# A change to a kernel

A Trainium2 kernel in Tile for eight cores. Each change is traced through the code before it is run; then its result is given, and at the end why.

## The inputs

From the reference program:

~~~python
kernel_name = 'mk_vit_tower_d1_tok_img1024_r4_1e751f'
~~~

The reference program's inputs, by name, type and shape, before any split over the cores:

~~~text
x: bfloat16 [2, 1, 1024, 256]
L0_tok_W1: bfloat16 [256, 128]
L0_tok_b1: bfloat16 [128]
L0_tok_W2: bfloat16 [128, 1]
L0_tok_b2: bfloat16 [1]
L0_attn_W_kv: bfloat16 [256, 64]
L0_attn_g_kv: bfloat16 [64]
L0_attn_W_kdec: bfloat16 [64, 256]
L0_attn_W_vdec: bfloat16 [64, 256]
L0_attn_W_q: bfloat16 [256, 128]
L0_attn_W_qdec: bfloat16 [128, 256]
L0_attn_W_krope: bfloat16 [256, 512]
L0_attn_W_qrope: bfloat16 [128, 512]
L0_attn_W_o: bfloat16 [256, 256]
L0_ffn_gate_weight: bfloat16 [8, 256]
L0_ffn_gate_up_proj: bfloat16 [8, 512, 256]
L0_ffn_down_proj: bfloat16 [8, 256, 256]
L0_ffn_similarity_matrix: bfloat16 [8, 8]
~~~

## The kernel

This version passes the check below. Parts that the changes do not touch are left out, as marked.

~~~python
import numpy as np
import concourse.bass as bass
from concourse import mybir
BF = mybir.dt.bfloat16
HF = mybir.dt.float16
F32 = mybir.dt.float32
U32 = mybir.dt.uint32
ALU = mybir.AluOpType
ACT = mybir.ActivationFunctionType
ENG = mybir.EngineType
AX = mybir.AxisListType
GROUPS = [list(range(8))]
def input_shard_spec():
    heads = ("core_b", "hbm")
    every = ("core_a", "core_b", "hbm")
    return {
        "x": ("core_a", None, None, None),
        "L0_attn_W_kdec": (None, heads),
        "L0_attn_W_vdec": (None, heads),
        "L0_attn_W_qdec": (None, heads),
        "L0_attn_W_krope": (None, heads),
        "L0_attn_W_qrope": (None, heads),
# ... lines 23 to 25 left out
def _rope_table():
    inv = 1.0 / 10000.0 ** (np.arange(0, 32, 2, dtype=np.float32) / 32)
    fr = np.outer(np.arange(1024, dtype=np.float32), inv)
    emb = np.concatenate([fr, fr], -1)
    cos = np.tile(np.cos(emb).T, (4, 1))
    sin = np.tile(np.sin(emb).T, (4, 1))
    return np.stack([cos, sin], 1).astype(np.float32)
def _pair_perms():
    p = np.zeros((128, 2, 2, 128), np.float32)
    for h in range(4):
        for d in range(32):
            dst = 64 * (h % 2) + d
            p[32 * h + d, h // 2, 0, dst] = 1.0
            if d < 16:
                p[32 * h + d + 16, h // 2, 1, dst] = -1.0
            else:
                p[32 * h + d - 16, h // 2, 1, dst] = 1.0
    return p.reshape(128, 512)
def drain(*gens):
    for g in gens:
        for _ in g:
            pass
def chain(*gens):
    for g in gens:
        yield from g
class Plan:
    RINGS = {"m": 2, "x": 1, "S": 2, "o": 1, "p": 4}
    LAT = 0.13
    def __init__(self):
        self.t = {}
        self.users = {}
    def add(self, name, eng, deps=(), fn=None, alloc=None, uses=(), at=0.0):
        assert name not in self.t, name
        deps = list(deps) + list(uses)
        self.t[name] = dict(eng=eng, deps=deps, fn=fn, alloc=alloc, uses=uses, at=at)
        if alloc:
            self.users.setdefault(name, []).append(name)
        for u in uses:
            self.users[u].append(name)
    def order(self):
        t = self.t
        succ = {n: [] for n in t}
        for n, v in t.items():
            for d in v["deps"]:
                succ[d].append(n)
        level = {}
        for n in reversed(list(t)):
            level[n] = min(t[n]["eng"].values()) + max([level[m] + self.LAT for m in succ[n]], default=0.0)
        end, free, rings, out = {}, {}, {k: [] for k in self.RINGS}, []
        on = {}
        todo = dict.fromkeys(t)
        def ring_free(k):
            held = rings[k]
            if len(held) < self.RINGS[k]:
                return 0.0
            us = self.users[held[-self.RINGS[k]]]
            return max(end[u] for u in us) + self.LAT if all(u in end for u in us) else None
        while todo:
            cand = []
            for n in todo:
                v = t[n]
                if any(d not in end for d in v["deps"]):
                    continue
                base, bank = v["at"], None
                if v["alloc"]:
                    opts = [(f, k) for k in v["alloc"] if (f := ring_free(k)) is not None]
                    if not opts:
                        continue
                    f, bank = min(opts, key=lambda o: o[0])
                    base = max(base, f)
                best = None
                for e, d in v["eng"].items():
                    st = max([base, free.get(e, 0.0)] + [end[x] + (0.0 if on[x] == e == "P" else self.LAT) for x in v["deps"]])
                    if best is None or st + d < best[0] + best[1]:
                        best = (st, d, e)
                cand.append((best[0], -level[n], n, best, bank))
            assert cand, ("stuck", list(todo)[:20], rings)
            first = min(c[0] for c in cand)
            st, _, n, (_, d, e), bank = min((c for c in cand if c[0] <= first + 0.02), key=lambda c: c[1])
            del todo[n]
            end[n], on[n] = st + d, e
            free[e] = st + d
            if bank:
                rings[bank].append(n)
            out.append((st, n, e, bank))
        self.end = end
        return out
    def emit(self):
        for _, n, e, bank in self.order():
            if self.t[n]["fn"]:
                self.t[n]["fn"](e, bank)
def kernel(tc, ins, outs):
    import ml_dtypes
    nc = tc.nc
    out = outs[0]
    x = ins["x"]
    SC = float(48.0 ** -0.5)
    eye = np.eye(128, dtype=np.float32)
    blk = np.kron(np.eye(2), np.ones((64, 64))).astype(np.float32)
    tri = -1.0e30 * np.tril(np.ones((128, 128), np.float32), -1)
    cb_d = nc.inline_tensor(np.concatenate([eye, blk, tri], 1).astype(ml_dtypes.bfloat16), name="consts_bf")
    ch_d = nc.inline_tensor(np.concatenate([eye, _pair_perms()], 1).astype(np.float16), name="consts_h")
    cs_d = nc.inline_tensor(_rope_table().astype(np.float16), name="rope_cs")
    cf = np.concatenate([eye, np.tile(np.arange(8, dtype=np.float32), (128, 1))], 1)
    cf_d = nc.inline_tensor(cf.astype(np.float32), name="consts_f32")
    bm = np.zeros((2, 128, 2), np.float32)
    bm[0, :, 0] = 1.0
    bm[1, :, 1] = 1.0
    bm_d = nc.inline_tensor(bm, name="batch_mask")
    with (
        tc.sbuf_pool(name="cst", bufs=1) as cst,
        tc.sbuf_pool(name="per", bufs=1) as per,
        tc.sbuf_pool(name="wrk", bufs=2) as wrk,
        tc.sbuf_pool(name="pp", bufs=4) as pp,
        tc.psum_pool(name="ps_s", bufs=2) as ps_s,
        tc.psum_pool(name="ps_o", bufs=1) as ps_o,
        tc.psum_pool(name="ps_m", bufs=2) as ps_m,
        tc.psum_pool(name="ps_x", bufs=1) as ps_x,
    ):
        def mtile(shape, dt=F32):
            return ps_m.tile(shape, dt, name="m", tag="m")
        def xtile(shape, dt=F32):
            return ps_x.tile(shape, dt, name="x", tag="x")
        def stile():
            return ps_s.tile([128, 2, 512], F32, name="s", tag="s")
        nc.scalar.preload_act_table_set("natural_log_exp_and_others")
        xs = [per.tile([128, 4, 256], BF, name=f"xs{c}") for c in range(2)]
        def load_x(c, lo, n, eng):
            r0 = c * 512 + lo * 128
            eng.dma_start(out=xs[c][:, lo:lo + n, :],
                          in_=x[0, 0, r0:r0 + 128 * n, :].rearrange("(t p) d -> p t d", p=128))
        load_x(0, 0, 2, nc.sync)
        cht = cst.tile([128, 640], HF, name="cht")
        nc.scalar.dma_start(out=cht[:], in_=ch_d[:, :])
        cbt = cst.tile([128, 384], BF, name="cbt")
        load_x(0, 2, 2, nc.sync)
        idb, blkones, trim = cbt[:, 0:128], cbt[:, 128:256], cbt[:, 256:384]
        idh = cht[:, 0:128]
        perm = cht[:, 128:640].rearrange("p (a b m) -> p a b m", a=2, b=2)
        w_q = cst.tile([128, 2, 128], BF, name="w_q")
        nc.scalar.dma_start(out=w_q[:], in_=ins["L0_attn_W_q"][:, :].rearrange("(k p) f -> p k f", p=128))
        w_kv = cst.tile([128, 2, 64], BF, name="w_kv")
        nc.sync.dma_start(out=w_kv[:], in_=ins["L0_attn_W_kv"][:, :].rearrange("(k p) f -> p k f", p=128))
        w_kr = cst.tile([128, 2, 128], BF, name="w_kr")
        nc.scalar.dma_start(out=w_kr[:], in_=ins["L0_attn_W_krope"][:, :].rearrange("(k p) f -> p k f", p=128))
        w_qr = cst.tile([128, 128], BF, name="w_qr")
        nc.sync.dma_start(out=w_qr[:], in_=ins["L0_attn_W_qrope"][:, :])
        cs = [cst.tile([128, 2, 512], HF, name=f"cs{c}") for c in range(2)]
        nc.scalar.dma_start(out=cs[0][:], in_=cs_d[:, :, 0:512])
        nc.sync.dma_start(out=cbt[:], in_=cb_d[:, :])
        w_kd0 = cst.tile([64, 64], BF, name="w_kd0")
        nc.gpsimd.dma_start(out=w_kd0[:], in_=ins["L0_attn_W_kdec"][:, :])
        w_qd0 = cst.tile([128, 64], BF, name="w_qd0")
        nc.gpsimd.dma_start(out=w_qd0[:], in_=ins["L0_attn_W_qdec"][:, :])
        gkv0 = cst.tile([128, 1], BF, name="gkv0")
        for hf in range(2):
            nc.gpsimd.dma_start(out=gkv0[64 * hf:64 * hf + 64, :], in_=ins["L0_attn_g_kv"][:].rearrange("(p o) -> p o", o=1))
        w_vd = cst.tile([64, 64], BF, name="w_vd")
        nc.gpsimd.dma_start(out=w_vd[:], in_=ins["L0_attn_W_vdec"][:, :])
        load_x(1, 0, 4, nc.sync)
        nc.sync.dma_start(out=cs[1][:], in_=cs_d[:, :, 512:1024])
        wgu = per.tile([128, 4, 256], BF, name="wgu")
        nc.sync.dma_start(out=wgu[:], in_=ins["L0_ffn_gate_up_proj"][0].rearrange("(t p) h -> p t h", p=128))
        wdn = per.tile([128, 2, 256], BF, name="wdn")
        nc.sync.dma_start(out=wdn[:], in_=ins["L0_ffn_down_proj"][0].rearrange("(t p) f -> p t f", p=128))
        gw = cst.tile([8, 256], BF, name="gw")
        nc.sync.dma_start(out=gw[:], in_=ins["L0_ffn_gate_weight"][:, :])
        pid = nc.sync.partition_id()
        bmask = cst.tile([128, 2], F32, name="bmask")
        nc.sync.dma_start(out=bmask[:], in_=bm_d[bass.ds(pid // 4, 1), :, :].rearrange("o p b -> (o p) b"))
        w_o = cst.tile([128, 2, 256], BF, name="w_o")
        nc.sync.dma_start(out=w_o[:], in_=ins["L0_attn_W_o"][:, :].rearrange("(k p) f -> p k f", p=128))
        xres = []
        for c in range(2):
            t = per.tile([128, 256], BF, name=f"xres{c}")
            nc.sync.dma_start(out=t[:], in_=x[0, 0, bass.ds((pid % 4) * 128 + c * 512, 128), :])
            xres.append(t)
        cft = cst.tile([128, 136], F32, name="cft")
        nc.sync.dma_start(out=cft[:], in_=cf_d[:, :])
        idf, iota8 = cft[:, 0:128], cft[:, 128:136]
        sim0 = cst.tile([8, 8], BF, name="sim0")
        nc.sync.dma_start(out=sim0[:], in_=ins["L0_ffn_similarity_matrix"][:, :])
        w_kd = cst.tile([64, 2, 2, 64], BF, name="w_kd")
        w_qd = cst.tile([128, 2, 2, 64], BF, name="w_qd")
        V = [per.tile([128, 4, 4, 17], HF, name=f"V{c}") for c in range(2)]
        KH = [per.tile([128, 4, 512], HF, name=f"KH{c}") for c in range(2)]
        zb = cst.tile([128, 512], BF, name="zb")
# ... lines 213 to 217 left out
        eps5 = cst.tile([128, 1], F32, name="eps5")
        nc.vector.memset(eps5[:], 1e-5)
        eps6 = cst.tile([128, 1], F32, name="eps6")
        nc.vector.memset(eps6[:], 1e-6)
        ones_f = cst.tile([128, 128], F32, name="ones_f")
        nc.vector.memset(ones_f[:], 1.0)
        e_base = cst.tile([128, 8], F32, name="e_base")
        nc.gpsimd.memset(e_base[:], float(np.e))
        mhalf = cst.tile([128, 2], F32, name="mhalf")
# ... lines 227 to 231 left out
        gkv = cst.tile([128, 1], F32, name="gkv")
# ... lines 233 to 235 left out
        wall = per.tile([128, 8, 1536], BF, name="wall")
        gateT = cst.tile([128, 2, 8], F32, name="gateT")
        gsum = cst.tile([128, 8], F32, name="gsum")
        idm = cst.tile([128, 2, 128], BF, name="idm")
        K1 = cst.tile([8, 8], F32, name="K1")
        K2 = cst.tile([8, 8], F32, name="K2")
        mine = per.tile([128, 1536], BF, name="wmine")
        def plan_experts(pl):
            tps = {}
            def et(n):
                tp = tps[n] = mtile([128, 512], BF)
                for t in range(4):
                    if n < 2:
                        src = wgu[:, t, 128 * n:128 * n + 128]
                    else:
                        src = wdn[:, t % 2, 128 * (t // 2):128 * (t // 2) + 128]
                    nc.tensor.transpose(tp[:, 128 * t:128 * t + 128], src, idb)
            def spread_wall(e, b):
                with tc.collective(replica_groups=GROUPS, shared_outs=[wall[:]], sems=1) as cc:
                    (sem,) = cc.sems
                    inc = cc.remote_dma_broadcast_einops(wall[:], mine[:], remote_sem=sem, repeat="R p f -> S p R f")
                    cc.wait_inc(sem, inc, acquire=[wall[:]])
# ... lines 258 to 262 left out
            def gt():
                tps["g"] = mtile([128, 2, 8], BF)
                for k in range(2):
                    nc.tensor.transpose(tps["g"][:, k, :], gw[:, 128 * k:128 * k + 128], idb[0:8, 0:8])
            def gate_ev():
                nc.vector.tensor_copy(gateT[:], tps["g"][:])
                for b in range(2):
                    nc.gpsimd.tensor_scalar(idm[:, b, :], idb, bmask[:, b:b + 1], None, op0=ALU.mult)
            def gp():
                tps["s"] = mtile([128, 8])
                for k in range(2):
                    nc.tensor.matmul(tps["s"][:], lhsT=ones_f[:], rhs=gateT[:, k, :], start=(k == 0), stop=(k == 1))
# ... lines 275 to 278 left out
        def gate_sum(gp):
            nc.vector.tensor_scalar(gsum[:], gp[:], -1.0, None, op0=ALU.mult)
            simf = cst.tile([8, 8], F32, name="simf")
            nc.gpsimd.tensor_copy(simf[:], sim0[:])
            nc.gpsimd.tensor_scalar(K1[:], simf[:], 0.7, None, op0=ALU.is_ge)
            nc.gpsimd.tensor_tensor(K1[:], K1[:], simf[:], op=ALU.mult)
            noti = cst.tile([8, 8], F32, name="noti")
            nc.gpsimd.tensor_scalar(noti[:], idf[0:8, 0:8], -1.0, 1.0, op0=ALU.mult, op1=ALU.add)
            nc.gpsimd.tensor_tensor(K1[:], K1[:], noti[:], op=ALU.mult)
            nc.gpsimd.tensor_scalar(noti[:], idf[0:8, 0:8], 1.0e30, None, op0=ALU.mult)
            nc.gpsimd.tensor_tensor(K1[:], K1[:], noti[:], op=ALU.add)
            nc.gpsimd.tensor_scalar(K2[:], idf[0:8, 0:8], 0.1, None, op0=ALU.mult)
        QP = [[per.tile([128, 512], HF, name=f"QP{c}{hp}") for hp in range(2)] for c in range(2)]
        def warm(n, cols=512):
            t = ps_o.tile([128, 512], F32, name="o", tag="o")
            for _ in range(n):
                nc.tensor.matmul(t[:, 0:cols], lhsT=zb[:, 0:128], rhs=zb[:, 0:cols], start=True, stop=True)
        class PhaseA:
            def __init__(self, c):
                self.c = c
                self.pr = {}
                for nm, shp, dt in (("st", [128, 4, 6], F32), ("mv", [128, 4, 2], F32), ("lv", [128, 4], F32),
                                    ("rs", [128, 4], F32), ("xn", [128, 4, 256], HF), ("xnT", [128, 2, 512], HF)):
                    setattr(self, nm, wrk.tile(shp, dt, name=nm))
            def stat(self, t):
                nc.vector.bn_stats(self.st[:, t, :], xs[self.c][:, t, :])
                nc.vector.bn_aggr(self.mv[:, t, :], self.st[:, t, :])
            def stats(self, hf):
                for t in (2 * hf, 2 * hf + 1):
                    self.stat(t)
            def rstd(self, hf, n=2):
                ts = slice(2 * hf, 2 * hf + n)
                nc.scalar.activation(self.lv[:, ts], self.mv[:, ts, 1], ACT.Ln, bias=eps5[:])
                nc.scalar.activation(self.rs[:, ts], self.lv[:, ts], ACT.Exp, scale=-0.5)
            def norm(self, hf, eng):
                for tt in (2 * hf, 2 * hf + 1):
                    eng.tensor_scalar(self.xn[:, tt, :], xs[self.c][:, tt, :], self.mv[:, tt, 0:1],
                                            self.rs[:, tt:tt + 1], op0=ALU.subtract, op1=ALU.mult)
            def trans_mm(self, hf):
                self.tp = getattr(self, "tp", {})
                tp = self.tp[hf] = mtile([128, 2, 256], HF)
                for t in range(2):
                    for k in range(2):
                        nc.tensor.transpose(tp[:, k, 128 * t:128 * t + 128],
                                            self.xn[:, 2 * hf + t, 128 * k:128 * k + 128], idh)
            def trans_ev(self, hf, act):
                (nc.scalar.copy if act else nc.vector.tensor_copy)(self.xnT[:, :, 256 * hf:256 * hf + 256], self.tp[hf][:])
            def qc_mm(self, dst):
                self.qcp = dst
                for k in range(2):
                    nc.tensor.matmul(self.qcp, lhsT=w_q[:, k, :], rhs=self.xnT[:, k, :], start=(k == 0), stop=(k == 1))
            def qc_ev(self, act):
                self.qc = wrk.tile([128, 512], HF, name="qc")
                (nc.scalar.copy if act else nc.vector.tensor_copy)(self.qc[:], self.qcp)
            def kv_mm(self):
                self.kvp = xtile([128, 256])
                for hf in range(2):
                    for k in range(2):
                        nc.tensor.matmul(self.kvp[64 * hf:64 * hf + 64, :], lhsT=w_kv[:, k, :],
                                         rhs=self.xnT[:, k, 256 * hf:256 * hf + 256], start=(k == 0), stop=(k == 1))
            def kv_sq(self):
                self.sq = wrk.tile([128, 256], BF, name="sq")
                nc.scalar.activation(self.sq[:], self.kvp[:], ACT.Square)
            def ss_mm(self, dst):
                self.ssp = dst
                nc.tensor.matmul(dst, lhsT=blkones, rhs=self.sq[:], start=True, stop=True)
            def kv_rms(self):
                lkv = wrk.tile([128, 256], F32, name="lkv")
                nc.scalar.activation(lkv[:], self.ssp, ACT.Ln, scale=1.0 / 64, bias=eps6[:])
                self.rkv = wrk.tile([128, 256], F32, name="rkv")
                nc.scalar.activation(self.rkv[:], lkv[:], ACT.Exp, scale=-0.5)
            def kv_norm(self):
                self.kvn = wrk.tile([64, 512], HF, name="kvn")
                for hf in range(2):
                    hs = slice(64 * hf, 64 * hf + 64)
                    nc.vector.scalar_tensor_tensor(self.kvn[:, 256 * hf:256 * hf + 256], self.kvp[hs, :],
                                                   gkv[hs, 0:1], self.rkv[hs, :], op0=ALU.mult, op1=ALU.mult)
            def rope_mm(self, name, a=None):
                a = mtile([128, 512])[:] if a is None else a
                ops = [(w_qr[:], self.qc[:])] if name == "q" else [(w_kr[:, k, :], self.xnT[:, k, :]) for k in range(2)]
                for i, (w, r) in enumerate(ops):
                    nc.tensor.matmul(a, lhsT=w, rhs=r, start=(i == 0), stop=(i == len(ops) - 1))
                setattr(self, "a" + name, a)
            def rope_t(self, name):
                t = wrk.tile([128, 2, 512], HF, name="t" + name)
                nc.vector.tensor_tensor(t[:], getattr(self, "a" + name).unsqueeze(1).broadcast_to([128, 2, 512]),
                                        cs[self.c][:], op=ALU.mult)
                setattr(self, "t" + name, t)
            def perms(self, name, hp, dst=None):
                t = getattr(self, "t" + name)
                pr = self.pr[name, hp] = mtile([128, 512])[:] if dst is None else dst
                for s in range(2):
                    nc.tensor.matmul(pr, lhsT=perm[:, hp, s, :], rhs=t[:, s, :], start=(s == 0), stop=False)
            def content(self, name, hp):
                wc = (w_qd if name == "q" else w_kd)[:, hp].rearrange("p b s -> p (b s)")
                rc = (self.qc if name == "q" else self.kvn)[:]
                nc.tensor.matmul(self.pr[name, hp], lhsT=wc, rhs=rc, start=False, stop=True)
            def pair_mm(self, name, hp, dst=None):
                self.perms(name, hp, dst)
                self.content(name, hp)
            def pair_ev(self, name, hp, act):
                pr = self.pr[name, hp]
                if name == "q":
                    (nc.scalar.copy if act else nc.vector.tensor_copy)(QP[self.c][hp][:], pr)
                else:
                    for hh in range(2):
                        self.k_ev(hp, hh, act)
            def k_ev(self, hp, hh, act):
                hs = slice(64 * hh, 64 * hh + 64)
                (nc.scalar.copy if act else nc.vector.tensor_copy)(KH[self.c][hs, 2 * hp + hh, :],
                                                                   self.pr["k", hp][hs, :])
            def vals_mm(self, vp):
                self.vp = vp
                for t in range(4):
                    nc.tensor.matmul(vp[:, t, :], lhsT=self.kvn[:, 128 * t:128 * t + 128], rhs=w_vd[:], start=True, stop=True)
            def vals_ev(self, act):
                (nc.scalar.copy if act else nc.vector.tensor_copy)(
                    V[self.c][:, :, :, 0:16], self.vp.rearrange("p t (h s) -> p t h s", h=4))
        def bank(k):
            return stile()[:, 0, :] if k == "S" else (xtile if k == "x" else mtile)([128, 512])[:]
        def plan_a(pl, c, X):
# ... lines 400 to 402 left out
            for t in range(4):
                add(n("st") + str(t), {"D": 0.47}, at=arrive[t // 2], fn=lambda e, b, t=t: X.stat(t))
            for hf in range(2):
                h = str(hf)
                add(n("rs") + h, {"A": 0.45}, [n("st") + str(2 * hf), n("st") + str(2 * hf + 1)], lambda e, b, hf=hf: X.rstd(hf))
                add(n("nm") + h, {"D": 0.52}, [n("rs") + h], lambda e, b, hf=hf: X.norm(hf, nc.vector))
                add(n("tr") + h, {"P": 0.26}, [n("nm") + h], lambda e, b, hf=hf: X.trans_mm(hf), alloc="m")
                add(n("xe") + h, {"D": 0.33, "A": 0.48}, fn=lambda e, b, hf=hf: X.trans_ev(hf, e == "A"), uses=[n("tr") + h])
            xe = [n("xe") + "0", n("xe") + "1"]
            any_ = ("m", "S") if c == 0 else ("m",)
            add(n("rk"), {"P": 0.53}, xe, lambda e, b: X.rope_mm("k", bank(b)), alloc=any_)
            add(n("kv"), {"P": 0.40}, xe, lambda e, b: X.kv_mm(), alloc="x")
            add(n("qc"), {"P": 0.53}, xe, lambda e, b: X.qc_mm(bank(b)), alloc=any_)
            add(n("tk"), {"D": 1.14}, fn=lambda e, b: X.rope_t("k"), uses=[n("rk")], at=15.5)
            add(n("qv"), {"A": 0.48, "D": 0.60}, fn=lambda e, b: X.qc_ev(e == "A"), uses=[n("qc")])
            add(n("sq"), {"A": 0.27}, fn=lambda e, b: X.kv_sq(), uses=[n("kv")])
            add(n("ss"), {"P": 0.13}, [n("sq")], lambda e, b: X.ss_mm(bank(b)[:, 0:256]), alloc=any_)
            add(n("rq"), {"P": 0.26}, [n("qv")], lambda e, b: X.rope_mm("q", bank(b)), alloc=any_)
            add(n("rm"), {"A": 0.82}, fn=lambda e, b: X.kv_rms(), uses=[n("ss")])
            add(n("tq"), {"D": 1.14}, fn=lambda e, b: X.rope_t("q"), uses=[n("rq")])
            add(n("kn"), {"D": 0.80}, [n("rm")], lambda e, b: X.kv_norm(), uses=[n("kv")])
            for hp in range(2):
                h = str(hp)
                add(n("pq") + h, {"P": 0.79}, [n("tq")], lambda e, b, hp=hp: X.pair_mm("q", hp, bank(b)), alloc=any_)
                add(n("eq") + h, {"A": 0.48, "D": 0.60}, fn=lambda e, b, hp=hp: X.pair_ev("q", hp, e == "A"), uses=[n("pq") + h])
                add(n("pk") + h, {"P": 0.79}, [n("tk"), n("kn")], lambda e, b, hp=hp: X.pair_mm("k", hp, bank(b)), alloc=any_)
                add(n("ek") + h, {"A": 0.96, "D": 1.20}, fn=lambda e, b, hp=hp: X.pair_ev("k", hp, e == "A"), uses=[n("pk") + h])
            add(n("va"), {"P": 0.20}, [n("kn")], lambda e, b: X.vals_mm(bank(b)[:, 0:256].rearrange("p (t f) -> p t f", t=4)), alloc=any_)
            add(n("ve"), {"A": 0.26, "D": 0.33}, fn=lambda e, b: X.vals_ev(e == "A"), uses=[n("va")])
        oh1 = [per.tile([128, 9], F32, name=f"oh{g}") for g in range(2)]
        rcv = [per.tile([128, 8, 64], HF, name=f"rcv{c}") for c in range(2)]
        class Attn:
            def __init__(self, c):
                self.c = c
                self.nk = 4 * (c + 1)
                self.units = [(i, hp) for b in range(c + 1) for hp in range(2) for i in range(4 * b, 4 * b + 4)]
                self.ss, self.p, self.o = {}, {}, None
            def off(self, u):
                i = self.units[u][0]
                return 128 * (i % 4) if i // 4 == self.c else 0
            def scores(self, u):
                c = self.c
                i, hp = self.units[u]
                ci, ti, off = i // 4, i % 4, self.off(u)
                s = self.ss[u] = stile()
                for hh in range(2):
                    diag = ci == c
                    if diag:
                        nc.tensor.matmul(s[:, hh, off:off + 128], lhsT=idb, rhs=trim, start=True, stop=False,
                                         skip_group_check=True)
                    nc.tensor.matmul(s[:, hh, off:512], lhsT=KH[ci][:, 2 * hp + hh, 128 * ti:128 * ti + 128],
                                     rhs=QP[c][hp][:, off:512], start=not diag, stop=True, skip_group_check=True)
            def exp(self, u):
                off = self.off(u)
                p = self.p[u] = pp.tile([128, 2, 512], BF, name="p", tag="p")
                nc.scalar.activation(p[:, :, off:512], self.ss.pop(u)[:, :, off:512], ACT.Exp, scale=SC)
            def pv(self, u):
                i, hp = self.units[u]
                ci, ti = i // 4, i % 4
                if u == 0:
                    self.o = ps_o.tile([128, 16, 17], F32, name="o", tag="o")
                    attn_o[self.c] = self.o
                p = self.p.pop(u)
                for qt in range(self.off(u) // 128, 4):
                    for hh in range(2):
                        h = 2 * hp + hh
                        nc.tensor.matmul(self.o[:, 4 * qt + h, :], lhsT=p[:, hh, 128 * qt:128 * qt + 128],
                                         rhs=V[ci][:, ti, h, :], start=(u == 0 and qt == 0 and hh == 0),
                                         stop=(i == self.nk - 1), skip_group_check=True)
            def run(self):
                for u in range(len(self.units)):
                    self.scores(u)
                    self.exp(u)
                    self.pv(u)
            def plan(self, pl):
                c = self.c
                n = lambda s, u: f"{s}{c}_{u}"
                for u, (i, hp) in enumerate(self.units):
                    ci = i // 4
                    w = 512 - self.off(u)
                    deps = [f"eq{c}{hp}", f"ek{ci}{hp}"]
                    pl.add(n("sc", u), {"P": 0.00052 * (2 * w + (256 if ci == c else 0))}, deps,
                           lambda e, b, u=u: self.scores(u), alloc="S")
                    prev = [n("ex", u - 1)] if u else ([f"ex0_7"] if c else [])
                    pl.add(n("ex", u), {"A": 0.07 + 0.00081 * 2 * w}, prev, lambda e, b, u=u: self.exp(u), alloc="p",
                           uses=[n("sc", u)])
                    more = dict(alloc="o") if u == 0 else dict()
                    pl.add(n("pv", u), {"P": 0.025 * 2 * (w // 128)}, [f"ve{ci}"], lambda e, b, u=u: self.pv(u),
                           uses=[n("ex", u)] + ([n("pv", 0)] if u else []), **more)
        attn_o, attn_den = {}, {}
        def health(c):
            ok = wrk.tile([128, 16], F32, name="ok")
            nc.vector.tensor_scalar(ok[:], attn_den[c], 1e-18, None, op0=ALU.is_ge)
            nc.vector.scalar_tensor_tensor(ok[:], attn_den[c], 1e18, ok[:], op0=ALU.is_le, op1=ALU.mult)
            nc.vector.reduce_sum(oh1[c][:, 8:9], ok[:], axis=AX.X)
        snd = [per.tile([128, 8, 64], HF, name=f"snd{c}") for c in range(2)]
        def reciprocals(c):
            rcp = per.tile([128, 16], F32, name=f"rcp{c}")
            nc.vector.reciprocal(rcp[:], attn_o[c][:, :, 16])
            attn_den[c] = rcp[:]
        def send_o(c):
            for b in range(2):
                nc.vector.tensor_tensor(
                    snd[c][:, 4 * b:4 * b + 4, :].rearrange("p t (h d) -> p (t h) d", h=4), attn_o[c][:, :, 0:16],
                    attn_den[c].unsqueeze(2).broadcast_to([128, 16, 16]), op=ALU.mult)
        def exchange_o(c):
            with tc.collective(replica_groups=GROUPS, shared_outs=[rcv[c][:]], sems=1) as cc:
                (sem,) = cc.sems
                inc = cc.remote_dma_broadcast_einops(rcv[c][:], snd[c][:], remote_sem=sem, rearrange="R p S f -> S p R f")
                cc.wait_inc(sem, inc, acquire=[rcv[c][:]])
        hres = [per.tile([128, 256], F32, name=f"h{g}") for g in range(2)]
        xT = [per.tile([128, 2, 128], BF, name=f"x2T{g}") for g in range(2)]
        aT = [per.tile([8, 128], F32, name=f"aT{g}") for g in range(2)]
        keep = {}
        class Post:
            def __init__(self, g):
                self.g = g
            def tmm(self):
                g = self.g
                tp = self.tp = mtile([128, 2, 128])
                for k in range(2):
                    for b in range(2):
                        nc.tensor.matmul(tp[:, k, :], lhsT=rcv[g][:, 4 * b + 2 * k:4 * b + 2 * k + 2, :].rearrange("p r f -> p (r f)"),
                                         rhs=idm[:, b, :], start=(b == 0), stop=(b == 1))
            def tev(self, act):
                self.attT = wrk.tile([128, 2, 128], HF, name="attT")
                (nc.scalar.copy if act else nc.vector.tensor_copy)(self.attT[:], self.tp[:])
            def omm(self):
                op = self.op = xtile([128, 256])
                nc.tensor.matmul(op[:], lhsT=idb, rhs=xres[self.g][:], start=True, stop=False)
                for k in range(2):
                    nc.tensor.matmul(op[:], lhsT=self.attT[:, k, :], rhs=w_o[:, k, :], start=False, stop=(k == 1))
            def hmm(self):
                hp_ = self.hp = mtile([128, 2, 128])
                for m in range(2):
                    ms = slice(128 * m, 128 * m + 128)
                    nc.tensor.matmul(hp_[:, m, :], lhsT=xres[self.g][:, ms], rhs=idb, start=True, stop=False)
                    for k in range(2):
                        nc.tensor.matmul(hp_[:, m, :], lhsT=w_o[:, k, ms], rhs=self.attT[:, k, :], start=False, stop=(k == 1))
            def stats(self):
                st = wrk.tile([128, 6], F32, name="st2")
                self.mv = wrk.tile([128, 2], F32, name="mv2")
                nc.vector.bn_stats(st[:], self.op[:])
                nc.vector.bn_aggr(self.mv[:], st[:])
                ve = wrk.tile([128, 1], F32, name="ve")
                nc.vector.tensor_scalar(ve[:], self.mv[:, 1:2], 1e-5, None, op0=ALU.add)
                self.rs = wrk.tile([128, 1], F32, name="rs2")
                nc.gpsimd.tensor_tensor(self.rs[:], ve[:], mhalf[:, 0:1], op=ALU.pow)
            def hev(self, act):
                self.hT = wrk.tile([128, 2, 128], F32, name="hT")
                (nc.scalar.copy if act else nc.vector.tensor_copy)(self.hT[:], self.hp[:])
            def lmm(self):
                self.lp = mtile([128, 8])
                for k in range(2):
                    nc.tensor.matmul(self.lp[:], lhsT=self.hT[:, k, :], rhs=gateT[:, k, :], start=(k == 0), stop=(k == 1))
            def norm(self):
                self.xn = wrk.tile([128, 256], BF, name="xn2")
                nc.vector.tensor_scalar(self.xn[:], self.op[:], self.mv[:, 0:1], self.rs[:], op0=ALU.subtract, op1=ALU.mult)
            def keep_h(self, act):
                (nc.scalar.copy if act else nc.vector.tensor_copy)(hres[self.g][:], self.op[:])
            def xmm(self):
                self.xp = mtile([128, 2, 128], BF)
                for k in range(2):
                    nc.tensor.transpose(self.xp[:, k, :], self.xn[:, 128 * k:128 * k + 128], idb)
            def xev(self, act):
                (nc.scalar.copy if act else nc.vector.tensor_copy)(xT[self.g][:], self.xp[:])
            def router(self):
                g = self.g
                lg = wrk.tile([128, 8], F32, name="lg")
                nc.vector.scalar_tensor_tensor(lg[:], gsum[:], self.mv[:, 0:1], self.lp[:], op0=ALU.mult, op1=ALU.add)
                m8 = wrk.tile([128, 8], F32, name="m8")
                i8 = wrk.tile([128, 8], U32, name="i8")
                nc.vector.max(m8[:], lg[:])
                nc.vector.max_index(i8[:], m8[:], lg[:])
                idx = wrk.tile([128, 2], F32, name="idx")
                nc.vector.tensor_copy(idx[:], i8[:, 0:2])
                nc.vector.tensor_scalar(oh1[g][:, 0:8], iota8, idx[:, 0:1], None, op0=ALU.is_equal)
                keep[g] = (m8, idx, self.rs)
            def run(self):
                for f in (self.tmm, lambda: self.tev(False), self.omm, self.hmm, self.stats, lambda: self.hev(False),
                          self.lmm, self.norm, lambda: self.keep_h(True), self.xmm, lambda: self.xev(False), self.router):
                    f()
# ... lines 585 to 600 left out
        def weights_tanh(g):
            m8, idx, rs = keep[g]
            d = per.tile([128, 1], F32, name="wd")
            nc.vector.tensor_scalar(d[:], m8[:, 1:2], m8[:, 0:1], rs[:, 0:1], op0=ALU.subtract, op1=ALU.mult)
            dm = wrk.tile([128, 8], F32, name="dm")
            nc.vector.tensor_scalar(dm[:], m8[:], m8[:, 0:1], rs[:, 0:1], op0=ALU.subtract, op1=ALU.mult)
            ex = per.tile([128, 8], F32, name="exc")
            nc.gpsimd.tensor_tensor(ex[:], e_base[:], dm[:], op=ALU.pow)
            keep["ex"] = ex
            yield
            th = wrk.tile([128, 1], F32, name="th")
            nc.scalar.activation(th[:], d[:], ACT.Tanh, scale=0.5)
            yield
            w2 = wrk.tile([128, 2], F32, name="w2")
            for k, sg in ((1, 0.5), (0, -0.5)):
                nc.vector.tensor_scalar(w2[:, k:k + 1], th[:], sg, 0.5, op0=ALU.mult, op1=ALU.add)
            a2 = wrk.tile([128, 8], F32, name="a2")
            nc.vector.tensor_scalar(a2[:], iota8, idx[:, 1:2], w2[:, 1:2], op0=ALU.is_equal, op1=ALU.mult)
            nc.vector.scalar_tensor_tensor(A_w[g][:], oh1[g][:, 0:8], w2[:, 0:1], a2[:], op0=ALU.mult, op1=ALU.add)
            yield
        def clip_check(g):
            ex = keep["ex"]
            sm = wrk.tile([128, 1], F32, name="sm")
            nc.vector.reduce_sum(sm[:], ex[:], axis=AX.X)
            s2 = wrk.tile([128, 1], F32, name="s2")
            nc.vector.tensor_tensor(s2[:], ex[:, 0:1], ex[:, 1:2], op=ALU.add)
            fine = wrk.tile([128, 1], F32, name="fine")
            nc.vector.scalar_tensor_tensor(fine[:], sm[:], 1e-12, s2[:], op0=ALU.mult, op1=ALU.is_le)
            nc.vector.tensor_tensor(oh1[g][:, 8:9], oh1[g][:, 8:9], fine[:], op=ALU.mult)
        A_w = [per.tile([128, 8], F32, name=f"A{g}") for g in range(2)]
        aTb = per.tile([8, 128], BF, name="aTb")
        cbc = per.tile([128, 8, 128], BF, name="cbc")
        cps = {}
        def spread_mm(half):
            cp = cps[half] = mtile([128, 4, 128])
            for e in range(4):
                ee = 4 * half + e
                nc.tensor.matmul(cp[:, e, :], lhsT=idb[0:8, ee:ee + 1].broadcast_to([8, 128]), rhs=aTb[:],
                                 start=True, stop=True)
        def spread_ev(half, act):
            (nc.scalar.copy if act else nc.vector.tensor_copy)(cbc[:, 4 * half:4 * half + 4, :], cps[half][:])
        def weights(g, turned):
            m8, idx, rs = keep[g]
            dm = wrk.tile([128, 8], F32, name="dm")
            nc.vector.tensor_scalar(dm[:], m8[:], m8[:, 0:1], rs[:, 0:1], op0=ALU.subtract, op1=ALU.mult)
            ex = wrk.tile([128, 8], F32, name="ex")
            if g == 0:
                yield
                nc.scalar.activation(ex[:], dm[:], ACT.Exp)
            else:
                nc.gpsimd.tensor_tensor(ex[:], e_base[:], dm[:], op=ALU.pow)
            yield
            sm = wrk.tile([128, 1], F32, name="sm")
            nc.vector.reduce_sum(sm[:], ex[:], axis=AX.X)
            s2 = wrk.tile([128, 1], F32, name="s2")
            nc.vector.tensor_tensor(s2[:], ex[:, 0:1], ex[:, 1:2], op=ALU.add)
            dn = wrk.tile([128, 1], F32, name="dn")
            nc.vector.scalar_tensor_tensor(dn[:], sm[:], 1e-12, s2[:], op0=ALU.mult, op1=ALU.max)
            rd = wrk.tile([128, 1], F32, name="rd")
            nc.vector.reciprocal(rd[:], dn[:])
            w2 = wrk.tile([128, 2], F32, name="w2")
            nc.vector.tensor_scalar(w2[:], ex[:, 0:2], rd[:, 0:1], None, op0=ALU.mult)
            a2 = wrk.tile([128, 8], F32, name="a2")
            nc.vector.tensor_scalar(a2[:], iota8, idx[:, 1:2], w2[:, 1:2], op0=ALU.is_equal, op1=ALU.mult)
            a = A_w[g]
            nc.vector.scalar_tensor_tensor(a[:], oh1[g][:, 0:8], w2[:, 0:1], a2[:], op0=ALU.mult, op1=ALU.add)
            yield
            ap_ = mtile([8, 128])
            nc.tensor.transpose(ap_[:], a[:], idf)
            yield
            nc.vector.tensor_copy(turned[:], ap_[:])
            yield
        call = per.tile([8, 8, 9], F32, name="call")
        R = per.tile([8, 8], F32, name="Rmap")
        flag = per.tile([1, 2], U32, name="flag")
        cst_cp = {}
        def counts_mm():
            cp = cst_cp[0] = mtile([8, 9])
            for g in range(2):
                nc.tensor.matmul(cp[:], lhsT=ones_f[:, 0:8], rhs=oh1[g][:], start=(g == 0), stop=(g == 1))
        def counts_ev():
            cnt = per.tile([8, 9], F32, name="cnt")
            nc.vector.tensor_copy(cnt[:], cst_cp[0][:])
            with tc.collective(replica_groups=GROUPS, shared_outs=[call[:]], sems=1) as cc:
                (sem,) = cc.sems
                inc = cc.remote_dma_broadcast_einops(call[:], cnt[:], remote_sem=sem, repeat="R p f -> S p R f")
                cc.wait_inc(sem, inc, acquire=[call[:]])
        def reroute():
            tot = wrk.tile([8, 9], F32, name="tot")
            nc.vector.reduce_sum(tot[:], call[:].rearrange("p r f -> p f r"), axis=AX.X)
            sm = wrk.tile([8, 8], F32, name="simm")
            nc.vector.scalar_tensor_tensor(sm[:], tot[:, 0:8], 0.5, K1[:], op0=ALU.is_gt, op1=ALU.mult)
            nc.vector.tensor_tensor(sm[:], sm[:], K2[:], op=ALU.add)
            b8 = wrk.tile([8, 8], F32, name="b8")
            bi = wrk.tile([8, 8], U32, name="bi")
            nc.vector.max(b8[:], sm[:])
            nc.vector.max_index(bi[:], b8[:], sm[:])
            bj = wrk.tile([8, 1], F32, name="bj")
            nc.vector.tensor_copy(bj[:], bi[:, 0:1])
            nc.vector.tensor_scalar(R[:], iota8[0:8, :], bj[:, 0:1], None, op0=ALU.is_equal)
            yield
        def checks():
            tot = wrk.tile([8, 9], F32, name="tot")
            nc.vector.reduce_sum(tot[:], call[:].rearrange("p r f -> p f r"), axis=AX.X)
            nc.vector.tensor_scalar(tot[:, 8:9], tot[:, 8:9], -(8.0 * 2 * 128 * 16 - 1), None, op0=ALU.add)
            mn = wrk.tile([8, 1], F32, name="mn")
            nc.vector.tensor_reduce(mn[:], tot[:], axis=AX.X, op=ALU.min)
            nc.vector.tensor_scalar(flag[:, 0:1], tot[0:1, 8:9], 0.5, None, op0=ALU.is_lt)
            nc.vector.tensor_scalar(flag[:, 1:2], mn[0:1, :], 0.5, None, op0=ALU.is_lt)
        cw = [per.tile([128, 8], BF, name=f"cw{g}") for g in range(2)]
        def combine_w(g):
            cp = mtile([128, 8])
            nc.tensor.matmul(cp[:], lhsT=aT[g][:], rhs=R[:], start=True, stop=True)
            nc.vector.tensor_copy(cw[g][:], cp[:])
            yield
        ob = [per.tile([128, 256], BF, name=f"ob{g}") for g in range(2)]
        class Moe:
            def __init__(self, g, ys):
                self.g, self.ys, self.t, self.hm, self.yp, self.sg, self.u = g, ys, {}, {}, {}, {}, {}
            def gu(self, j):
                t = self.t[j] = stile()
                for ee in range(2):
                    for ft in range(4):
                        for k in range(2):
                            c0 = 512 * k + 128 * ft
                            nc.tensor.matmul(t[:, ee, 128 * ft:128 * ft + 128], lhsT=wall[:, 2 * j + ee, c0:c0 + 128],
                                             rhs=xT[self.g][:, k, :], start=(k == 0), stop=(k == 1))
            def act(self, j):
                self.sg[j] = wrk.tile([128, 2, 256], BF, name="sg")
                nc.scalar.activation(self.sg[j][:], self.t[j][:, :, 0:256], ACT.Silu)
            def up(self, j, act):
                self.u[j] = wrk.tile([128, 2, 256], BF, name="up")
                (nc.scalar.copy if act else nc.vector.tensor_copy)(self.u[j][:], self.t[j][:, :, 256:512])
            def mul(self, j):
                self.hm[j] = wrk.tile([128, 2, 256], BF, name="hm")
                nc.vector.tensor_tensor(self.hm[j][:], self.sg[j][:], self.u[j][:], op=ALU.mult)
            def fold(self, j):
                f = wrk.tile([128, 2, 256], BF, name="sgc")
                nc.vector.tensor_tensor(f[:].rearrange("p e (t n) -> p e t n", t=2),
                                        self.sg[j][:].rearrange("p e (t n) -> p e t n", t=2),
                                        cbc[:, 2 * j:2 * j + 2, :].unsqueeze(2).broadcast_to([128, 2, 2, 128]), op=ALU.mult)
                self.sg[j] = f
            def down_all(self, j):
                if j == 0:
                    self.acc = ps_o.tile([128, 256], F32, name="o", tag="o")
                for ee in range(2):
                    for kf in range(2):
                        c0 = 1024 + 256 * kf
                        nc.tensor.matmul(self.acc[:], lhsT=self.hm[j][:, ee, 128 * kf:128 * kf + 128],
                                         rhs=wall[:, 2 * j + ee, c0:c0 + 256], start=(j == 0 and ee == 0 and kf == 0),
                                         stop=(j == 3 and ee == 1 and kf == 1))
            def take(self, j):
                g = self.g
                for ee in range(2):
                    e = 2 * j + ee
                    dst = ob[g] if e == 7 else hres[g]
                    nc.vector.scalar_tensor_tensor(dst[:], self.yp[j][:, ee, :], A_w[g][:, e:e + 1], hres[g][:],
                                                   op0=ALU.mult, op1=ALU.add)
            def down(self, j):
                yp = self.yp[j] = mtile([128, 2, 256])
                for ee in range(2):
                    for kf in range(2):
                        c0 = 1024 + 256 * kf
                        nc.tensor.matmul(yp[:, ee, :], lhsT=self.hm[j][:, ee, 128 * kf:128 * kf + 128],
                                         rhs=wall[:, 2 * j + ee, c0:c0 + 256], start=(kf == 0), stop=(kf == 1))
            def save(self, j):
                nc.scalar.copy(self.ys[:, 2 * j:2 * j + 2, :], self.yp[j][:])
        def finish(g, ob):
            oall = per.tile([128, 8, 256], BF, name=f"oall{g}")
            with tc.collective(replica_groups=GROUPS, shared_outs=[oall[:]], sems=1) as cc:
                (sem,) = cc.sems
                inc = cc.remote_dma_broadcast_einops(oall[:], ob[:], remote_sem=sem, repeat="R p f -> S p R f")
                cc.wait_inc(sem, inc, acquire=[oall[:]])
            ov = out[:, :, :].rearrange("b (c j p) d -> c p b j d", c=2, p=128)[g]
            iv = oall[:].rearrange("p (b j) d -> p b j d", b=2)
            for b, eng in ((0, nc.sync), (1, nc.scalar if g == 1 else nc.sync)):
                eng.dma_start(out=ov[:, b], in_=iv[:, b])
        ys = per.tile([128, 8, 256], BF, name="ys")
        def true_max():
            onesb = cst.tile([2, 512], HF, name="onesb")
            nc.vector.memset(onesb[:], 1024.0)
            mx = per.tile([128, 2, 4, 4], F32, name="mx")
            for c in range(2):
                for qt in range(4):
                    for h in range(4):
                        lhs = QP[c][h // 2][:, 128 * qt:128 * qt + 128]
                        s = stile()
                        for ci in range(c + 1):
                            n = 512 if ci < c else 128 * (qt + 1)
                            nc.tensor.matmul(s[:, ci, 0:n], lhsT=lhs, rhs=KH[ci][:, h, 0:n], start=True, stop=(ci < c),
                                             skip_group_check=True)
                        nc.tensor.matmul(s[:, c, n - 128:n], lhsT=trim, rhs=idb, start=False, stop=True,
                                         skip_group_check=True)
                        m2 = wrk.tile([128, 2], F32, name="m2")
                        for ci in range(c + 1):
                            n = 512 if ci < c else 128 * (qt + 1)
                            nc.vector.tensor_reduce(m2[:, ci:ci + 1], s[:, ci, 0:n], axis=AX.X, op=ALU.max)
                        if c == 1:
                            nc.vector.tensor_tensor(mx[:, c, qt, h:h + 1], m2[:, 0:1], m2[:, 1:2], op=ALU.max)
                        else:
                            nc.vector.tensor_copy(mx[:, c, qt, h:h + 1], m2[:, 0:1])
            hl = per.tile([128, 32, 2], HF, name="hl")
            ms = wrk.tile([128, 32], F32, name="ms")
            mf = ms[:]
            nc.vector.tensor_scalar(mf, mx[:].rearrange("p c t h -> p (c t h)"), 1.0 / 1024, None, op0=ALU.mult)
            hi = wrk.tile([128, 32], HF, name="mhi")
            nc.vector.tensor_copy(hi[:], mf)
            nc.vector.tensor_scalar(hl[:, :, 0], hi[:], -1.0, None, op0=ALU.mult)
            nc.vector.tensor_tensor(hl[:, :, 1], hi[:], mf, op=ALU.subtract)
            tp = mtile([64, 128], HF)
            nc.tensor.transpose(tp[:], hl[:].rearrange("p a b -> p (a b)"), idh)
            mt = per.tile([64, 128], HF, name="mt")
# ... lines 813 to 820 left out
        def shifted():
            true_max()
            for c in range(2):
                Attn(c).run()
                reciprocals(c)
                send_o(c)
                exchange_o(c)
                health(c)
        def general():
# ... lines 830 to 835 left out
            for g in range(2):
                m = Moe(g, ys)
                for j in range(4):
                    m.gu(j)
                    m.act(j)
                    m.up(j, True)
                    m.mul(j)
                    m.down(j)
# ... lines 844 to 846 left out
        def diag(g):
            dg = wrk.tile([128, 8, 128], BF, name="dg")
            nc.vector.tensor_tensor(dg[:], idb.unsqueeze(1).broadcast_to([128, 8, 128]),
                                    cw[g][:].unsqueeze(2).broadcast_to([128, 8, 128]), op=ALU.mult)
            return dg
        def combine(g, ys, dg):
            cp = mtile([128, 256])
            for e in range(8):
                nc.tensor.matmul(cp[:], lhsT=dg[:, e, :], rhs=ys[:, e, :], start=(e == 0), stop=(e == 7))
            nc.vector.tensor_tensor(ob[g][:], cp[:], hres[g][:], op=ALU.add)
            finish(g, ob[g])
        with tc.manual_schedule(engines={ENG.PE, ENG.Activation, ENG.DVE}):
# ... lines 859 to 864 left out
            for c in range(2):
                at = Attn(c)
                at.plan(pl)
                last = f"pv{c}_{len(at.units) - 1}"
                pvs = [f"pv{c}_{u}" for u in range(len(at.units))]
                pl.add(f"rcp_{c}", {"D": 0.18}, pvs[1:], uses=pvs[:1], fn=lambda e, b, c=c: reciprocals(c))
                pl.add(f"snd_{c}", {"D": 0.68}, [f"rcp_{c}"], uses=pvs[:1], fn=lambda e, b, c=c: send_o(c))
# ... lines 872 to 893 left out
            for g in range(2):
                m = ms[g]
                for j in range(4):
# ... lines 897 to 899 left out
                    add(n("ac"), {"A": 0.48}, ["tab"], uses=[n("gu")], fn=lambda e, b, m=m, j=j: m.act(j))
                    add(n("up"), {"A": 0.48, "D": 0.6}, uses=[n("gu")], fn=lambda e, b, m=m, j=j: m.up(j, e == "A"))
                    pre = [n("ac")]
                    if g == 0:
                        add(n("fo"), {"D": 0.34}, [n("ac"), f"spe{j // 2}"], lambda e, b, m=m, j=j: m.fold(j))
                        pre = [n("fo")]
                    add(n("mu"), {"D": 0.34}, pre + [n("up")], lambda e, b, m=m, j=j: m.mul(j))
                    if g == 0:
                        add(n("dn"), {"P": 0.54}, [n("mu")] + ([n("dn", j - 1)] if j else []),
# ... lines 909 to 931 left out
~~~

## The check

Each version is built for the chip and then run in the instruction-level simulator with its race detector on. The run must end, and the outputs must be finite and agree with the reference within bounds. A version can fail by a data race, a semaphore race, a deadlock, NaN or inf, wrong values, a read of memory that it has not written, or a refusal by the build. The simulator fills memory that was never written with NaN and refuses most reads of bytes that still belong to an earlier tile. Tile gives a tile its slot at its first write; tiles of one tag take their slots in the order in which the code first writes them, while other ready work may be reordered; a deadlock over slots is found when the kernel is built.

## Change 1, to the kernel above

~~~diff
--- before.py
+++ after.py
@@ -101,7 +101,9 @@
                 cand.append((best[0], -level[n], n, best, bank))
             assert cand, ("stuck", list(todo)[:20], rings)
             first = min(c[0] for c in cand)
-            st, _, n, (_, d, e), bank = min((c for c in cand if c[0] <= first + 0.02), key=lambda c: c[1])
+            pick = min((c for c in cand if c[0] <= first + 0.02), key=lambda c: c[1])
+            late = pick[0] + min(0.35, 0.6 * pick[3][1])
+            st, _, n, (_, d, e), bank = min((c for c in cand if c[3][2] == pick[3][2] and c[0] <= late), key=lambda c: c[1])
             del todo[n]
             end[n], on[n] = st + d, e
             free[e] = st + d
@@ -137,6 +139,7 @@
         tc.sbuf_pool(name="per", bufs=1) as per,
         tc.sbuf_pool(name="wrk", bufs=2) as wrk,
         tc.sbuf_pool(name="pp", bufs=4) as pp,
+        tc.sbuf_pool(name="hid", bufs=8) as hid,
         tc.psum_pool(name="ps_s", bufs=2) as ps_s,
         tc.psum_pool(name="ps_o", bufs=1) as ps_o,
         tc.psum_pool(name="ps_m", bufs=2) as ps_m,
@@ -480,10 +483,11 @@
                 for u, (i, hp) in enumerate(self.units):
                     ci = i // 4
                     w = 512 - self.off(u)
-                    deps = [f"eq{c}{hp}", f"ek{ci}{hp}"]
+                    deps = [f"eq{c}{hp}", f"ek{ci}{hp}"] + ([n("ex", u - 2)] if u > 1 else [])
                     pl.add(n("sc", u), {"P": 0.00052 * (2 * w + (256 if ci == c else 0))}, deps,
                            lambda e, b, u=u: self.scores(u), alloc="S")
                     prev = [n("ex", u - 1)] if u else ([f"ex0_7"] if c else [])
+                    prev += [n("pv", u - 4)] if u > 3 else []
                     pl.add(n("ex", u), {"A": 0.07 + 0.00081 * 2 * w}, prev, lambda e, b, u=u: self.exp(u), alloc="p",
                            uses=[n("sc", u)])
                     more = dict(alloc="o") if u == 0 else dict()
@@ -726,16 +730,16 @@
                             nc.tensor.matmul(t[:, ee, 128 * ft:128 * ft + 128], lhsT=wall[:, 2 * j + ee, c0:c0 + 128],
                                              rhs=xT[self.g][:, k, :], start=(k == 0), stop=(k == 1))
             def act(self, j):
-                self.sg[j] = wrk.tile([128, 2, 256], BF, name="sg")
+                self.sg[j] = hid.tile([128, 2, 256], BF, name="sg")
                 nc.scalar.activation(self.sg[j][:], self.t[j][:, :, 0:256], ACT.Silu)
             def up(self, j, act):
-                self.u[j] = wrk.tile([128, 2, 256], BF, name="up")
+                self.u[j] = hid.tile([128, 2, 256], BF, name="up")
                 (nc.scalar.copy if act else nc.vector.tensor_copy)(self.u[j][:], self.t[j][:, :, 256:512])
             def mul(self, j):
-                self.hm[j] = wrk.tile([128, 2, 256], BF, name="hm")
+                self.hm[j] = hid.tile([128, 2, 256], BF, name="hm")
                 nc.vector.tensor_tensor(self.hm[j][:], self.sg[j][:], self.u[j][:], op=ALU.mult)
             def fold(self, j):
-                f = wrk.tile([128, 2, 256], BF, name="sgc")
+                f = hid.tile([128, 2, 256], BF, name="sgc")
                 nc.vector.tensor_tensor(f[:].rearrange("p e (t n) -> p e t n", t=2),
                                         self.sg[j][:].rearrange("p e (t n) -> p e t n", t=2),
                                         cbc[:, 2 * j:2 * j + 2, :].unsqueeze(2).broadcast_to([128, 2, 2, 128]), op=ALU.mult)
~~~

### Trace

1. Hunks in order.
 - `Plan.order`: the single `min` becomes `pick`, then a second `min` over candidates on `pick`'s engine whose start is at most `late = pick[0] + min(0.35, 0.6 * d)`. This alters the emission order of every planned task on PE, Activation and DVE.
 - New pool `hid`, SBUF, `bufs=8`.
 - `Attn.plan`: `sc u` gains a dependency on `ex u-2`, and `ex u` gains one on `pv u-4`.
 - `Moe`: tags `sg`, `up`, `hm`, `sgc`, each `[128, 2, 256]` BF, move from `wrk` (2 slots) to `hid` (8 slots).

2. Is the new selection well formed? A candidate is `(best[0], -level[n], n, best, bank)` with `best = (st, d, e)`. So `pick[3][1]` is the duration and `pick[3][2]` the engine. The filtered set contains `pick` itself because `late >= pick[0]`, so `min` is never empty. The unpacking `st, _, n, (_, d, e), bank` matches the tuple.

3. Does the new order still respect dependencies? Every candidate passed `any(d not in end ...)`, so its dependencies were already selected. `emit` walks `out` in selection order, so a producer in `deps` or `uses` is always written before its consumer. A sample trip: `pick` starts at 10.0 with d = 0.53, giving `late` = 10.318. A candidate on P at 10.2 with a greater level is taken, and `free["P"]` moves past it. The skipped task gets a later start. The cost is an idle stretch; the order stays topological.

4. Could start times out of order break the rings? `ring_free` looks at `held[-RINGS[k]]`, and `held` is appended in selection order, which is also the order of the first writes of that tag. With S = 2, the third S task needs every user of the first to be in `end`. Those users are therefore emitted earlier. A tile waiting for its slot in PSUM waits only on instructions already emitted, so engine queues that keep program order cannot form a cycle there.

5. Can the new edges make `level` fail? It runs through `reversed(list(t))` and reads `level[m]` for successors, so a successor must be inserted later.
 - `sc u` follows `ex u-2`, and `ex u` follows `pv u-4`, in the same loop.
 - First trips: u = 0 and 1 add nothing; u = 2 names `ex{c}_0`.
 - u = 4 names `pv{c}_0`, inserted four trips before.
 - Last trips: for c = 0 there are 8 units, so u = 7 names `ex0_5` and `pv0_3`. For c = 1 there are 16, so u = 15 names `ex1_13` and `pv1_11`.
 All names exist. `prev += ...` extends a list built in that trip, so nothing is shared between units.

6. Can the added edges leave `cand` empty? The chain is `sc u` after `ex u-2`, `ex u` after `sc u`, `ex u-1` and `pv u-4`, and `pv u` after `ex u`, `ve` and `pv 0`. All point to phase A, to an earlier unit or, within one unit, from `pv` back to `ex` and from `ex` back to `sc`, so there is no cycle. At the seam, `pv1_0` allocates the one `o` slot and needs `pv0_*`, `rcp_0` and `snd_0` selected. Those depend only on unit set 0. Meanwhile `ex1_0` to `ex1_3` may use the p ring after the last `pv0` tasks are placed. `ex1_4` needs `pv1_0`, which the p ring demanded in any case.

7. Could a greedy choice by level fill the `m` ring with tiles whose readers need another `m` tile? In the printed phase: `tr` is freed by `xe`, `rk` by `tk`, `qc` by `qv`, `ss` by `rm`, `rq` by `tq`, `pq` by `eq`, `pk` by `ek`, `va` by `ve`. Each reader depends only on its own producer, so a ready reader always exists. The x tile of `kv` waits for `kn`, reached through `ss`, which takes `m` or S and never x. For some of the later tasks the method bodies show the same shape (`tmm`/`tev`, `hmm`/`hev`, `xmm`/`xev`); `router`, which reads the tile of `lmm`, also reads `gsum`, and `take`, which reads the tile of `down`, also reads `A_w`. Their plan entries are left out, so those dependencies are unseen.

8. Does reordering harm PSUM accumulation? In `pv`, only u = 0, qt = 0, hh = 0 has `start`, and every other `pv` depends on `pv 0`. The Trainium skill's PSUM page states that a first_mm clears the bank's bits on its quadrants and later matmuls overwrite where clear and add where set. So units 1 to 15 may come in any order. `dn j` lists `dn j-1`, keeping `down_all`'s start at j = 0. Groups in `scores`, `pair_mm` and `gu` each lie within one task.

9. Which tiles have slots that `Plan` does not count? Among them those in `wrk`, with two slots per tag, and now those in `hid`, with eight. Under a freer order, a third write of a tag could be emitted before the readers of the first, and Activation would then wait on a DVE instruction behind it. The Moe tags were the ones written four to eight times: `sg` is written for g = 0 and 1, j = 0 to 3, so 8 times; `up` 8; `hm` 8; `sgc` 4, for g = 0 alone. With `bufs=8`, none of these waits for a slot in the planned part. `general` reuses the tags afterwards, and its loop is straight program order: `act`, `up`, `mul`, `down`. So the pool move removes exactly the wait that the new order could have turned into a deadlock.

10. Do other `wrk` tags exceed two planned writes? `PhaseA` has two instances, so `qc`, `sq`, `lkv`, `rkv`, `kvn`, `tk`, `tq` occur twice. `Post` has two, so `attT`, `hT`, `xn2`, `mv2`, `rs2`, `lg`, `m8`, `idx` occur twice. With `weights(0)` and `weights_tanh(1)`, `dm`, `w2` and `a2` occur twice; `sm` and `s2` occur once each in `weights` and `clip_check`. `tot` is in `reroute` and `checks`. None reaches three, going by the helpers printed; the entries that call them are partly hidden.

11. `fold` now sets `self.sg[j] = f` from `hid`. `mul` for g = 0 depends on `fo`, so it reads `sgc`; for g = 1 it reads `sg` after `ac`. No read precedes its write, and dtype, shape and engine are unchanged, so operands remain legal.

12. Space: each tag is 2 × 256 × 2 = 1024 bytes per partition, and 4 tags × 8 = 32 KiB, against 8 KiB before. The main holders: `per` about 75 KiB (`wall` 24, `KH` 8, `oall` 8), `cst` about 16, `wrk` about 40 without the Moe tags, `pp` 8. With `hid` that is about 171 KiB of roughly 208, a wide margin even with small hidden tiles. No PSUM pool changes.

13. Could Activation now run Silu between Exps in a harmful way? `ac` depends on `tab`. Function order costs table loads; the skill's ScalarE page says a load is placed before every activation that needs one, so values are not at stake.

14. Weighing: no fault follows from the printed lines. The riskiest change is the reordered emission over slots that `Plan` does not model, closed by `bufs=8` in `hid` and the two-write counts of the `wrk` tags. The remaining doubt is an unlisted ordering need in the hidden plan entries, which would appear as a slot deadlock first. A pass is expected.

Verdict before the run: it passes the check (chance of passing: 83 in 100).

### Result

The version passed the check.

## Why change 1 passed

A near version deadlocked:

~~~text
concourse.bass_interp.DeadlockException: Deadlock detected!
Tile up_1042 (needed by I-1043, InstTensorCopy from kernel.py::736) is waiting for a slot of tag 'up' (without tag= or offset=, a tile's tag is its name) of pool 'wrk' (bufs=2); all of that tag's slots are held by up_1001, up_904.
Tile s_1053 (needed by I-1054, InstMatmult from kernel.py::729) is waiting for a slot of tag 's' (without tag= or offset=, a tile's tag is its name) of pool 'ps_s' (bufs=2); all of that tag's slots are held by s_1019, s_971.
If the tiles on a line above must be live at the same time, raise bufs= for their tag or give some of them another tag.
[cut]
~~~

From that version to this one:

~~~diff
--- before.py
+++ after.py
@@ -140,4 +140,5 @@
         tc.sbuf_pool(name="wrk", bufs=2) as wrk,
         tc.sbuf_pool(name="pp", bufs=4) as pp,
+        tc.sbuf_pool(name="hid", bufs=8) as hid,
         tc.psum_pool(name="ps_s", bufs=2) as ps_s,
         tc.psum_pool(name="ps_o", bufs=1) as ps_o,
@@ -730,14 +731,14 @@
                                              rhs=xT[self.g][:, k, :], start=(k == 0), stop=(k == 1))
             def act(self, j):
-                self.sg[j] = wrk.tile([128, 2, 256], BF, name="sg")
+                self.sg[j] = hid.tile([128, 2, 256], BF, name="sg")
                 nc.scalar.activation(self.sg[j][:], self.t[j][:, :, 0:256], ACT.Silu)
             def up(self, j, act):
-                self.u[j] = wrk.tile([128, 2, 256], BF, name="up")
+                self.u[j] = hid.tile([128, 2, 256], BF, name="up")
                 (nc.scalar.copy if act else nc.vector.tensor_copy)(self.u[j][:], self.t[j][:, :, 256:512])
             def mul(self, j):
-                self.hm[j] = wrk.tile([128, 2, 256], BF, name="hm")
+                self.hm[j] = hid.tile([128, 2, 256], BF, name="hm")
                 nc.vector.tensor_tensor(self.hm[j][:], self.sg[j][:], self.u[j][:], op=ALU.mult)
             def fold(self, j):
-                f = wrk.tile([128, 2, 256], BF, name="sgc")
+                f = hid.tile([128, 2, 256], BF, name="sgc")
                 nc.vector.tensor_tensor(f[:].rearrange("p e (t n) -> p e t n", t=2),
                                         self.sg[j][:].rearrange("p e (t n) -> p e t n", t=2),
~~~

The place most likely to break is the Moe scratch under the freer `Plan.order`. The rings counted in `RINGS` are m, x, S, o and p; `sg`, `up`, `hm` and `sgc` are tags the planner does not see. The new second `min` may pick a task of higher level on the same engine, up to 0.35 later, so a third `up` copy may be emitted before the `mul` that reads the first; nothing in `Plan`, before or after the change, ties these tags to two slots.

The near version kept these tags in `wrk` (`bufs=2`). Its message says `up_1042`, written by a tensor copy, waits while `up_1001` and `up_904` hold both slots, and `s_1053` waits while `s_1019` and `s_971` hold both slots of `s`. `up` reads the `s` tile and only `mul` reads `up`; a copy that cannot start keeps its `s` tile, so the later `gu` matmul cannot start either. Which instruction holds `up_904` is cut off; likely it is a `mul` queued behind the blocked work.

Here `hid` has `bufs=8`. The planned phase writes `sg`, `up` and `hm` 2 × 4 = 8 times each and `sgc` 4 times, so no planned write waits for a slot. The rule comes from the code and the message: where the reads that would free its slots can be queued behind the blocked write or behind work that depends on it, a scratch tag that the planner does not count needs slots for every tile its order can hold open.

On a chip. No chip run of this version is shown, and a pass in the simulator leaves that open.

The trace in hindsight. The forecast was right. Step 9 decided it: it named the slots `Plan` does not count, counted 8, 8, 8 and 4 writes against `bufs=8`, and described the kind of wait that the near run then showed on `up`. Recounted, `hid` takes 4 × 8 × 1024 = 32768 bytes per partition, 32 KiB, as step 12 has it. Steps 5 and 6 hold: every new edge points to a lower unit.

Steps 7 and 10 rested partly on left-out plan entries; the pass settles for this build that no hidden ordering need deadlocks. The space total of step 12 was an estimate, and the build accepted the space.

To carry over. When a static planner is allowed to choose a freer emission order, list every tile tag that its ring model does not count and compare the tag's writes in the planned phase with its `bufs`.
